# A change to a kernel

A Trainium2 kernel in Tile for eight cores. Each change is traced through the code before it is run; then its result is given, and at the end why.

## The inputs

From the reference program:

~~~python
kernel_name = 'mk_decoder_postln_d1_seqx_r4_e9d6dc'
~~~

The reference program's inputs, by name, type and shape, before any split over the cores:

~~~text
x: bfloat16 [8, 112, 256]
ctx_1024: bfloat16 [8, 375, 256]
L0_attn_qkv_w: bfloat16 [768, 256]
L0_attn_qkv_b: bfloat16 [768]
L0_attn_proj_w: bfloat16 [256, 256]
L0_attn_proj_b: bfloat16 [256]
L0_xattn_ln_gamma: bfloat16 [256]
L0_xattn_ln_beta: bfloat16 [256]
L0_xattn_w_q: bfloat16 [256, 1024]
L0_xattn_w_kv: bfloat16 [256, 2048]
L0_xattn_w_out: bfloat16 [1024, 256]
L0_xattn_b_out: bfloat16 [256]
L0_xattn_gate: bfloat16 [1]
L0_ffn_gate_w: bfloat16 [256, 8]
L0_ffn_ew1: bfloat16 [8, 256, 512]
L0_ffn_ew2: bfloat16 [8, 256, 512]
L0_ffn_ew3: bfloat16 [8, 512, 256]
L0_ffn_sw1: bfloat16 [256, 512]
L0_ffn_sw2: bfloat16 [256, 512]
L0_ffn_sw3: bfloat16 [512, 256]
~~~

## The kernel

This version passes the check below.

~~~python
import math
import numpy as np
import ml_dtypes
import concourse.bass as bass
import concourse.tile as tile
from concourse import mybir
from concourse.replica_groups import get_cc_xor_peer_info
BF = mybir.dt.bfloat16
F32 = mybir.dt.float32
F32R = mybir.dt.float32r
I32 = mybir.dt.int32
ACT = mybir.ActivationFunctionType
ALU = mybir.AluOpType
AX = mybir.AxisListType
ET = mybir.EngineType
EPS = 1e-5
LNEXP = "natural_log_exp_and_others"
SILU = "silu_and_others"
N = 112
HD = 16
KB = 125
P_CAP = 2.0**120
L_SCALE = 2.0**-64
RL_MAX = 35.0
RL_MIN = -80.0
O_MAX = 2.0**96
R_LIM = 1e30
def input_shard_spec():
    return {"ctx_1024": (("core_a", "core_b", "hbm"), None, None)}
def _consts():
    ident = np.eye(128, dtype=np.float32)
    perm = np.zeros((128, 160), np.float32)
    for t in range(2):
        for h in range(2):
            for d in range(16):
                r = h * 16 + d
                perm[t * 32 + r, t * 64 + r] = 1.0
                if d < 8:
                    perm[t * 32 + r + 8, t * 64 + 32 + r] = -1.0
                else:
                    perm[t * 32 + r - 8, t * 64 + 32 + r] = 1.0
    for i in range(32):
        perm[64 + i, 128 + i] = 1.0
    iota = np.tile(np.arange(8, dtype=np.float32)[None, :], (128, 1))
    inv = 1.0 / 10000.0 ** (np.arange(0, HD, 2, dtype=np.float32) / HD)
    fr = np.arange(N, dtype=np.float32)[:, None] * inv[None, :]
    emb = np.concatenate([fr, fr], axis=-1)
    cos = np.tile(np.cos(emb).T, (8, 1))
    sin = np.tile(np.sin(emb).T, (8, 1))
    m0 = ((np.arange(128) % 32) < 16).astype(np.float32)[:, None]
    cb = np.concatenate([ident, perm, iota], axis=1).astype(ml_dtypes.bfloat16)
    cf = np.concatenate([cos, sin, m0, 1.0 - m0], axis=1).astype(np.float32)
    return cb, cf
def kernel(tc, ins, outs):
    nc = tc.nc
    out = outs[0]
    cb_np, cf_np = _consts()
    cb_d = nc.inline_tensor(cb_np, name="cbf")
    cf_d = nc.inline_tensor(cf_np, name="cff")
    V, A, T, G = nc.vector, nc.scalar, nc.tensor, nc.gpsimd
    from contextlib import ExitStack
    with ExitStack() as es:
        P = es.enter_context(tc.tile_pool(name="main", bufs=1))
        PS = es.enter_context(tc.tile_pool(name="ps", bufs=1, space=bass.MemoryType.PSUM))
        psum = PS.tile([128, 8, 512], F32, name="psum")
        def bank(i, shape, dt=F32):
            ap = psum[0 : shape[0], i, :]
            if dt != F32:
                ap = ap.bitcast(dt)
            ap = ap[:, 0 : math.prod(shape[1:])]
            ax = "abcd"[: len(shape) - 1]
            if len(ax) > 1:
                ap = ap.rearrange(f"p ({' '.join(ax)}) -> p {' '.join(ax)}", **dict(zip(ax, shape[1:])))
            return ap
        def sb(shape, dt, nm, **kw):
            return P.tile(shape, dt, name=nm, **kw)
        x, ctx = ins["x"], ins["ctx_1024"]
        es.enter_context(
            tc.manual_schedule(engines={ET.PE, ET.Activation, ET.DVE, ET.Pool, ET.SP})
        )
        wz = sb([128, 512], BF, "wz")
        V.memset(wz[:], 0.0)
        ones = sb([128, 128], BF, "ones")
        V.memset(ones[:], 1.0)
        epsc = sb([128, 2], F32, "epsc")
        V.memset(epsc[:, 0:1], EPS)
        V.memset(epsc[:, 1:2], EPS * EPS / (1.0 + EPS))
        cb = sb([128, 296], BF, "cb")
        cf = sb([128, 226], F32, "cf")
        xs = sb([128, 7, 256], BF, "xs")
        xf = x.rearrange("b n d -> (b n) d").rearrange("(t p) d -> p t d", p=128)
        nc.sync.dma_start(out=xs[:, 0:2, :], in_=xf[:, 0:2, :])
        A.dma_start(out=cb[:], in_=cb_d[:, :])
        pid_s = nc.sync.partition_id()
        wqkv = sb([96, 256], BF, "wqkv")
        bqkv = sb([96, 1], BF, "bqkv")
        wv = ins["L0_attn_qkv_w"].rearrange("(s r) d -> s r d", s=3)
        bv = ins["L0_attn_qkv_b"].rearrange("(s r o) -> s r o", s=3, o=1)
        nc.sync.dma_start(out=wqkv[:], in_=wv[:, bass.ds(pid_s * 32, 32), :])
        A.dma_start(out=xs[:, 2:4, :], in_=xf[:, 2:4, :])
        A.dma_start(out=xs[:, 4:7, :], in_=xf[:, 4:7, :])
        nc.sync.dma_start(out=bqkv[:], in_=bv[:, bass.ds(pid_s * 32, 32), :])
        nc.sync.dma_start(out=cf[:], in_=cf_d[:, :])
        cx = sb([KB, 3, 256], BF, "cx")
        A.dma_start(out=cx[:], in_=ctx[0].rearrange("(p k) d -> p k d", k=3))
        wkv = sb([128, 2, 2048], BF, "wkv")
        wkv_r = ins["L0_xattn_w_kv"].rearrange("(k p) m -> p k m", p=128)
        nc.sync.dma_start(out=wkv[:, :, 0:1024], in_=wkv_r[:, :, 0:1024])
        nc.sync.dma_start(out=wkv[:, :, 1024:2048], in_=wkv_r[:, :, 1024:2048])
        every = sb([N, 8, 256], BF, "every")
        G.memset(every[:], 0.0)
        wp = sb([128, 2, 256], BF, "wp")
        G.dma_start(out=wp[:], in_=ins["L0_attn_proj_w"].rearrange("(k p) m -> p k m", p=128))
        pb = sb([N, 256], BF, "pb")
        G.dma_start(out=pb[:], in_=ins["L0_attn_proj_b"].rearrange("(o d) -> o d", o=1).to_broadcast([N, 256]))
        gb = sb([128, 2, 2], BF, "gb")
        G.dma_start(out=gb[:, 0, :], in_=ins["L0_xattn_ln_gamma"].rearrange("(k p) -> p k", p=128))
        G.dma_start(out=gb[:, 1, :], in_=ins["L0_xattn_ln_beta"].rearrange("(k p) -> p k", p=128))
        xc = sb([N, 256], BF, "xc")
        nc.sync.dma_start(out=xc[:], in_=x[bass.ds(pid_s, 1), :, :].rearrange("o n d -> (o n) d"))
        wq = sb([128, 2, 1024], BF, "wq")
        nc.sync.dma_start(out=wq[:], in_=ins["L0_xattn_w_q"].rearrange("(k p) m -> p k m", p=128))
        wo = sb([128, 8, 256], BF, "wo")
        wo_r = ins["L0_xattn_w_out"].rearrange("(q t r d) m -> t r d q m", t=2, r=2, d=64)
        for t in range(2):
            for r in range(2):
                nc.sync.dma_start(out=wo[t * 64 : (t + 1) * 64].rearrange("d (q r) m -> r d q m", r=2)[r], in_=wo_r[t, r])
        w1 = sb([128, 9, 2, 512], BF, "w1")
        w2 = sb([128, 9, 2, 512], BF, "w2")
        w3 = sb([128, 9, 4, 256], BF, "w3")
        nc.sync.dma_start(out=w1[:, 8], in_=ins["L0_ffn_sw1"].rearrange("(k p) m -> p k m", p=128))
        nc.sync.dma_start(out=w2[:, 8], in_=ins["L0_ffn_sw2"].rearrange("(k p) m -> p k m", p=128))
        nc.sync.dma_start(out=w3[:, 8], in_=ins["L0_ffn_sw3"].rearrange("(k p) m -> p k m", p=128))
        for e0 in range(0, 8, 2):
            for (w, nm) in ((w1, "L0_ffn_ew1"), (w2, "L0_ffn_ew2"), (w3, "L0_ffn_ew3")):
                nc.sync.dma_start(
                    out=w[:, e0 : e0 + 2],
                    in_=ins[nm][e0 : e0 + 2].rearrange("e (k p) m -> p e k m", p=128),
                )
        ident = cb[:, 0:128]
        perm = cb[0:96, 128:288]
        cosT = cf[:, 0:112]
        sinT = cf[:, 112:224]
        A.preload_act_table_set(LNEXP)
        vx = sb([KB, 3, 16, 65], BF, "vx")
        wpp = sb([128, 2, 16, 32], BF, "wpp")
        vv = sb([N, 8, 2, 32], BF, "vv")
        for q in range(2):
            G.tensor_copy(wpp[:, :, :, q * 16 : q * 16 + 16], wp[:].rearrange("p k (j d) -> p k j d", d=16))
        gt = sb([N, 1], BF, "gt")
        G.dma_start(out=gt[:], in_=ins["L0_xattn_gate"].rearrange("(o d) -> o d", o=1).to_broadcast([N, 1]))
        bo = sb([N, 256], BF, "bo")
        G.dma_start(out=bo[:], in_=ins["L0_xattn_b_out"].rearrange("(o d) -> o d", o=1).to_broadcast([N, 256]))
        gw = sb([128, 2, 8], BF, "gw")
        G.dma_start(out=gw[:], in_=ins["L0_ffn_gate_w"].rearrange("(k p) m -> p k m", p=128))
        G.memset(vx[:, :, :, 64:65], 1.0)
        xpb = sb([N, 256], F32, "xpb")
        G.tensor_tensor(xpb[:], xc[:], pb[:], op=ALU.add)
        gwr = sb([128, 2, 8], F32R, "gwr")
        G.tensor_copy(gwr[:], gw[:])
        identf = sb([N, N], F32, "identf")
        G.tensor_copy(identf[:], ident[0:N, 0:N])
        identr = sb([N, N], F32R, "identr")
        G.tensor_copy(identr[:], ident[0:N, 0:N])
        onesr = sb([N, 128], F32R, "onesr")
        G.tensor_copy(onesr[:], ones[0:N, :])
        iota8 = sb([N, 8], F32, "iota8")
        G.tensor_copy(iota8[:], cb[0:N, 288:296])
        gbf = sb([128, 2, 2], F32, "gbf")
        G.tensor_scalar(gbf[:, 0, :], gb[:, 0, :], (1.0 + EPS) ** -0.5, None, op0=ALU.mult)
        G.tensor_copy(gbf[:, 1, :], gb[:, 1, :])
        bad = sb([128, 30], BF, "bad")
        G.memset(bad[:], 0.0)
        dps = bank(5, [128, 512])
        def fill(n, c=512, p=None):
            d = dps if p is None else p
            for _ in range(n):
                T.matmul(d[:, d.shape[1] - c :], lhsT=wz[:, 0 : d.shape[0]], rhs=wz[:, 0:c], start=True, stop=True)
        fill(5)
        xT = sb([128, 2, 896], BF, "xT")
        for u in range(4):
            nt = 2 if u < 3 else 1
            pt = bank(u, [128, 2, 2, 128], BF)
            for j in range(nt):
                for k in range(2):
                    T.transpose(pt[:, k, j, :], xs[:, 2 * u + j, k * 128 : (k + 1) * 128], ident)
            o = xT[:, :, u * 256 : u * 256 + nt * 128].rearrange("p k (j t) -> p k j t", j=nt)
            if u % 2 == 0:
                V.tensor_copy(o, pt[:, :, 0:nt, :])
            else:
                A.copy(o, pt[:, :, 0:nt, :])
        wT = sb([128, 2, 160], BF, "wT")
        pw = [bank(4, [128, 160]), bank(0, [128, 160])]
        for k in range(2):
            T.matmul(pw[k][:], lhsT=wqkv[:, k * 128 : (k + 1) * 128], rhs=perm, start=True, stop=True)
        V.tensor_copy(wT[:, 0], pw[0][:])
        A.copy(wT[:, 1], pw[1][:])
        cT = sb([128, 2, 3, KB], BF, "cT")
        pc = bank(5, [128, 2, 3, 128], BF)
        for b in range(3):
            for k in range(2):
                T.transpose(pc[:, k, b, 0:KB], cx[:, b, k * 128 : (k + 1) * 128], ident[0:KB, 0:KB])
        bq = sb([128, 4], F32, "bq")
        pbq = bank(6, [128, 4])
        for g in range(4):
            for t in range(4):
                T.matmul(pbq[g * 32 : (g + 1) * 32, t : t + 1], lhsT=perm[:, t * 32 : (t + 1) * 32], rhs=bqkv[:], start=True, stop=True)
        A.copy(bq[:], pbq[:])
        A.copy(cT[:], pc[:, :, :, 0:KB])
        wpT = sb([128, 4, 256], F32R, "wpT")
        def wp_tr(a2, bk):
            pw4 = bank(bk, [128, 2, 256], BF)
            for a in (2 * a2, 2 * a2 + 1):
                for k in range(2):
                    T.transpose(pw4[:, a % 2, k * 128 : (k + 1) * 128], wpp[:, k, 4 * a : 4 * a + 4, :].rearrange("p j d -> p (j d)"), ident)
            return pw4
        def qk_proj(bk, col):
            p = bank(bk, [128, 224])
            for k in range(2):
                for g in range(4):
                    T.matmul(
                        p[g * 32 : (g + 1) * 32, :],
                        lhsT=wT[:, k, col : col + 32],
                        rhs=xT[:, k, g * 224 : (g + 1) * 224],
                        start=(k == 0),
                        stop=(k == 1),
                    )
            return p
        def b2(ap):
            return ap.rearrange("p (b n) -> p b n", b=2)
        rot = {}
        def rope_mul(p, t, o):
            r = sb([128, 224], F32, f"rt{t}{o}")
            tab = (cosT, sinT)[o]
            V.scalar_tensor_tensor(b2(r[:]), b2(p[:]), bq[:, 2 * t + o : 2 * t + o + 1], tab[:, None, :].to_broadcast([128, 2, 112]), op0=ALU.add, op1=ALU.mult)
            rot[t, o] = r
        qa_ = qk_proj(7, 0)
        qb_ = qk_proj(0, 32)
        ka_ = qk_proj(1, 64)
        kb_ = qk_proj(2, 96)
        rope_mul(qa_, 0, 0)
        rope_mul(qb_, 0, 1)
        rope_mul(ka_, 1, 0)
        q0 = sb([128, 224], F32, "q0")
        V.tensor_tensor(q0[:], rot[0, 0][:], rot[0, 1][:], op=ALU.add)
        rope_mul(kb_, 1, 1)
        kr = sb([128, 224], F32R, "kr")
        V.tensor_tensor(kr[:], rot[1, 0][:], rot[1, 1][:], op=ALU.add)
        wp0 = wp_tr(0, 6)
        A.activation(wpT[:, 0:2], wp0[:], ACT.Copy, scale=L_SCALE)
        qm = sb([128, 2, 224], F32R, "qm")
        for h in range(2):
            A.activation(qm[:, h, :], q0[:], ACT.Copy, scale=cf[:, 224 + h : 225 + h])
        pv = bank(3, [N, 8, 32])
        T.matmul(pv[:], lhsT=bqkv[:].to_broadcast([96, N]), rhs=perm[:, None, 128:160].to_broadcast([96, 8, 32]), start=True, stop=False)
        for b in range(8):
            for k in range(2):
                T.matmul(pv[:, b, :], lhsT=xT[:, k, b * N : (b + 1) * N], rhs=wT[:, k, 128:160], start=False, stop=(k == 1 and b == 7))
        pvr = pv[:].rearrange("p b (h d) -> p b h d", h=2)
        V.tensor_copy(vv[:, :, :, 0:16], pvr)
        V.tensor_tensor(vv[:, :, :, 16:32], pvr, vv[:, :, :, 0:16], op=ALU.subtract)
        wp1 = wp_tr(1, 5)
        kT = sb([128, 8, 375], BF, "kT")
        pks = {}
        def kevac(m, eng):
            if eng is A:
                A.copy(kT[:, m, :], pks[m][:])
            else:
                eng.tensor_copy(kT[:, m, :], pks[m][:])
        def kprep(m, bk, eng):
            pks[m] = bank(bk, [128, 375])
            for k in range(2):
                T.matmul(pks[m][:], lhsT=wkv[:, k, m * 128 : (m + 1) * 128], rhs=cT[:, k].rearrange("p b t -> p (b t)"), start=(k == 0), stop=(k == 1))
            if eng is not None:
                kevac(m, eng)
        def rfill(n, bk):
            fill(n, 512, bank(bk, [128, 512]))
        pvs = {}
        def vevac(b, hf, eng):
            o = vx[:, b, hf * 8 : hf * 8 + 8, 0:64]
            i_ = pvs[b, hf][:].rearrange("p (h d) -> p h d", h=8)
            if eng is A:
                A.copy(o, i_)
            else:
                eng.tensor_copy(o, i_)
        def vprep(b, hf, bk, eng):
            pvs[b, hf] = bank(bk, [KB, 512])
            for k in range(2):
                T.matmul(pvs[b, hf][:], lhsT=cT[:, k, b, :], rhs=wkv[:, k, 1024 + hf * 512 : 1536 + hf * 512], start=(k == 0), stop=(k == 1))
            if eng is not None:
                vevac(b, hf, eng)
        eg = sb([N, 1], F32, "eg")
        tg = sb([N, 1], F32, "tg")
        def gate_prep():
            eg1 = sb([N, 1], F32, "eg1")
            V.tensor_scalar(eg1[:], eg[:], 1.0, None, op0=ALU.add)
            eg2 = sb([N, 1], F32, "eg2")
            V.reciprocal(eg2[:], eg1[:])
            V.tensor_scalar(tg[:], eg2[:], -2.0, 1.0, op0=ALU.mult, op1=ALU.add)
        flag, tiles = {}, {}
        def chain(safe):
            sfx = "s" if safe else ""
            def t_(shape, dt, nm, **kw):
                if nm not in tiles or kw:
                    tiles[nm] = sb(shape, dt, nm + sfx, **kw)
                return tiles[nm]
            def diag(nm, p):
                dg = t_([N, 4, N], BF, p)
                V.tensor_tensor(dg[:], ident[0:N, None, 0:N].to_broadcast([N, 4, N]), nm[:, :, None].to_broadcast([N, 4, N]), op=ALU.mult)
                return dg
            def stats(r, nm):
                st = t_([N, 6], F32, f"st{nm}")
                V.bn_stats(st[:], r[:])
                ag = t_([N, 2], F32, f"ag{nm}")
                V.bn_aggr(ag[:], st[:])
                return ag
            def centered(r, ag, nm):
                c = t_([N, 256], BF, f"c{nm}")
                V.tensor_scalar(c[:], r[:], ag[:, 0:1], None, op0=ALU.subtract)
                return c
            def rstd_of(ag, eps, nm):
                rs = t_([N, 1], F32, f"rs{nm}")
                ln = t_([N, 1], F32, f"ln{nm}")
                A.activation(ln[:], ag[:, 1:2], ACT.Ln, bias=epsc[0:N, 0:1] if eps == EPS else epsc[0:N, 1:2])
                A.activation(rs[:], ln[:], ACT.Exp, scale=-0.5)
                return rs
            if safe:
                A.preload_act_table_set(LNEXP)
            pT = t_([N, 2, 8, 112], BF, "pT")
            sbank = [7, 0, 1, 6]
            def smatmul(st, g, start):
                for b in range(2):
                    T.matmul(st[:, :, b, :], lhsT=kr[g * 32 : (g + 1) * 32, b * N : (b + 1) * N], rhs=qm[g * 32 : (g + 1) * 32, :, b * N : (b + 1) * N], start=start, stop=(start or b == 1))
            po = None
            rl = t_([128, 2, 224], F32, "rl")
            rc = t_([128, 2, 224], F32, "rc")
            oT = t_([128, 4, 112], F32R, "oT")
            def pvhalf(f):
                for c in range(4):
                    rhs = pT[:, :, 4 * f : 4 * f + 4, :].rearrange("p h b (i a c) -> p c a h (b i)", a=4, c=4)
                    for a in range(4):
                        T.matmul(sm[c * 32 : (c + 1) * 32, a, :, 4 * f : 4 * f + 4, :].rearrange("p h b i -> p h (b i)"), lhsT=ones[0:N, 0:32], rhs=rhs[:, c, a], start=True, stop=True)
                for b in range(4 * f, 4 * f + 4):
                    for h in range(2):
                        pg = pT[:, h, b, :].rearrange("p (i a c) -> p c a i", a=4, c=4)
                        for c in range(4):
                            T.matmul(po[c * 32 : (c + 1) * 32, :, h, b, :], lhsT=vv[:, b, h, :], rhs=pg[:, c], start=True, stop=True)
            def lnhalf(f):
                smv = sm[:, :, :, 4 * f : 4 * f + 4, :].rearrange("p a h b i -> p a h (b i)")
                rlv = rl[:, f].rearrange("p (a h r) -> p a h r", a=4, h=2)
                A.activation(rlv, smv, ACT.Ln, scale=L_SCALE)
                A.activation(rc[:, f], rl[:, f], ACT.Exp, scale=-1.0)
            def ohalf(f):
                oTv = oT[:].rearrange("p a (h b i) -> p a h b i", h=2, b=8)[:, :, :, 4 * f : 4 * f + 4, :].rearrange("p a h b i -> p a h (b i)")
                pov = po[:, :, :, 4 * f : 4 * f + 4, :].rearrange("p a h b i -> p a h (b i)")
                V.tensor_tensor(oTv, pov, rc[:, f].rearrange("p (a h r) -> p a h r", a=4, h=2), op=ALU.mult)
            def expo(g, st):
                pg = pT[:, :, 2 * g : 2 * g + 2, :]
                A.activation(pg, st[:], ACT.Exp, scale=0.25)
                if not safe:
                    V.tensor_scalar(pg, pg, P_CAP, None, op0=ALU.min)
            if safe:
                for g in range(4):
                    s = bank(4 + g % 2, [N, 2, 2, 112])
                    for h in range(2):
                        for b in range(2):
                            T.matmul(s[:, h, b, :], lhsT=qm[g * 32 : (g + 1) * 32, h, b * N : (b + 1) * N], rhs=kr[g * 32 : (g + 1) * 32, b * N : (b + 1) * N], start=True, stop=True)
                    nm = t_([N, 4], BF, f"nma{g}")
                    V.tensor_reduce(nm[:], s[:].rearrange("p h b k -> p (h b) k"), axis=AX.X, op=ALU.max, negate=True)
                    dg = diag(nm, f"dga{g}")
                    st = bank(sbank[g], [N, 2, 2, 112])
                    T.matmul(st[:].rearrange("p h b n -> p (h b n)"), lhsT=ones[0:N, 0:N], rhs=dg[:].rearrange("p j n -> p (j n)"), start=True, stop=False)
                    smatmul(st, g, False)
                    expo(g, st)
                po = bank(2, [128, 4, 2, 8, 7])
                sm = bank(3, [128, 4, 2, 8, 7])
                for f in range(2):
                    pvhalf(f)
                    lnhalf(f)
                    ohalf(f)
            else:
                sts = [bank(sbank[g], [N, 2, 2, 112]) for g in range(4)]
                for b in range(2):
                    for g in range(4):
                        T.matmul(sts[g][:, :, b, :], lhsT=kr[g * 32 : (g + 1) * 32, b * N : (b + 1) * N], rhs=qm[g * 32 : (g + 1) * 32, :, b * N : (b + 1) * N], start=True, stop=True)
                kevac(1, V)
                kprep(2, 4, None)
                expo(0, sts[0])
                kprep(3, 7, None)
                expo(1, sts[1])
                kevac(2, V)
                po = bank(2, [128, 4, 2, 8, 7])
                sm = bank(3, [128, 4, 2, 8, 7])
                pvhalf(0)
                kprep(4, 0, None)
                expo(2, sts[2])
                expo(3, sts[3])
                kevac(3, V)
                lnhalf(0)
                pvhalf(1)
                kprep(5, 4, None)
                ohalf(0)
                lnhalf(1)
                A.activation(eg[:], gt[:], ACT.Exp, scale=2.0)
                A.activation(wpT[:, 2:4], wp1[:], ACT.Copy, scale=L_SCALE)
                kprep(6, 6, None)
                vprep(0, 0, 1, None)
                kevac(4, A)
                kevac(5, A)
                vevac(0, 0, A)
                ohalf(1)
                kevac(6, V)
            if not safe:
                rlf = rl[:].rearrange("p f n -> p (f n)")
                oTf = oT[:].rearrange("p a n -> p (a n)").bitcast(F32)
                fl = sb([128, 4, 448], F32, "fl")
                for c, (src, lim, op) in enumerate(((rlf, RL_MAX, ALU.is_le), (rlf, RL_MIN, ALU.is_ge), (oTf, O_MAX, ALU.is_le), (oTf, -O_MAX, ALU.is_ge))):
                    G.tensor_scalar(fl[:, c], src, lim, 0.0, op0=op, op1=ALU.is_equal)
                G.tensor_tensor(fl[:, 0:2], fl[:, 0:2], fl[:, 2:4], op=ALU.add)
                G.tensor_tensor(fl[:, 0], fl[:, 0], fl[:, 1], op=ALU.add)
                for n in (224, 112, 56, 28, 14):
                    G.tensor_tensor(fl[:, 0, 0:n], fl[:, 0, 0:n], fl[:, 0, n : 2 * n], op=ALU.add)
                G.tensor_copy(bad[:, 0:14], fl[:, 0, 0:14])
            pp = bank(3, [N, 256])
            for a in range(4):
                T.matmul(pp[:], lhsT=oT[:, a, :], rhs=wpT[:, a, :], start=(a == 0), stop=(a == 3))
            if not safe:
                vprep(1, 0, 4, A)
                kprep(7, 5, None)
                vprep(2, 0, 0, None)
                vprep(0, 1, 1, None)
            r1 = t_([N, 256], F32, "r1")
            V.tensor_tensor(r1[:], pp[:], xpb[:], op=ALU.add)
            ag1 = stats(r1, "1")
            rsn = rstd_of(ag1, EPS * EPS / (1.0 + EPS), "n")
            xn = t_([N, 256], BF, "xn")
            c1 = centered(r1, ag1, "1")
            V.tensor_scalar(xn[:], c1[:], rsn[:], None, op0=ALU.mult)
            if not safe:
                vevac(2, 0, A)
                kevac(7, V)
            xnT = t_([128, 2, N], BF, "xnT")
            for k in range(2):
                pxn = bank((2, 3)[k], [128, 128], BF)
                T.transpose(pxn[:, 0:N], xn[:, k * 128 : (k + 1) * 128], ident[0:N, 0:N])
                if k == 0:
                    A.activation(xnT[:, k, :], pxn[:, 0:N], ACT.Identity, scale=gbf[:, 0, k : k + 1], bias=gbf[:, 1, k : k + 1])
                else:
                    V.tensor_scalar(xnT[:, k, :], pxn[:, 0:N], gbf[:, 0, k : k + 1], gbf[:, 1, k : k + 1], op0=ALU.mult, op1=ALU.add)
            if not safe:
                vprep(1, 1, 7, None)
            rs1 = rstd_of(ag1, EPS, "1")
            qT = t_([128, 8, N], BF, "qT")
            if not safe:
                vevac(0, 1, V)
            for u in range(4):
                pq = bank((6, 4, 3, 2)[u], [128, 2, N])
                for m in range(2):
                    mm = 2 * u + m
                    for k in range(2):
                        T.matmul(pq[:, m, :], lhsT=wq[:, k, mm * 128 : (mm + 1) * 128], rhs=xnT[:, k, :], start=(k == 0), stop=(k == 1))
                if u % 2 == 0:
                    A.copy(qT[:, 2 * u : 2 * u + 2, :], pq[:])
                else:
                    V.tensor_copy(qT[:, 2 * u : 2 * u + 2, :], pq[:])
            if not safe:
                vevac(1, 1, V)
                gate_prep()
            rv = t_([N, 16, 1], F32, "rv")
            px = t_([KB, 4, 3, 4, N], BF, "px")
            ring = [0]
            sring = [0, 1, 2, 3]
            dgs = {}
            def smax(G_):
                hf, par = G_ // 2, G_ % 2
                r0 = par * 64
                nm = t_([N, 4], BF, f"nmx{G_}")
                for j in range(4):
                    s = bank(j, [N, 375])
                    T.matmul(s[:], lhsT=qT[r0 : r0 + 64, 4 * hf + j, :], rhs=kT[r0 : r0 + 64, 4 * hf + j, :], start=True, stop=True)
                    V.tensor_reduce(nm[:, j : j + 1], s[:], axis=AX.X, op=ALU.max, negate=True)
                dgs[G_] = diag(nm, f"dgx{G_}")
            def xst(hf, b):
                sts = []
                for par in range(2):
                    st = bank(ring[0] % 4, [KB, 4, N])
                    ring[0] += 1
                    sts.append(st)
                    if safe:
                        T.matmul(st[:], lhsT=ones[0:N, 0:KB], rhs=dgs[2 * hf + par][:], start=True, stop=False)
                for j in range(4):
                    for par in range(2):
                        r0 = par * 64
                        T.matmul(
                            sts[par][:, j, :],
                            lhsT=kT[r0 : r0 + 64, 4 * hf + j, b * KB : (b + 1) * KB],
                            rhs=qT[r0 : r0 + 64, 4 * hf + j, :],
                            start=not safe,
                            stop=(not safe or j == 3),
                        )
                for par in range(2):
                    A.activation(px[:, 2 * hf + par, b], sts[par][:], ACT.Exp, scale=0.125)
            pvos = {}
            def xpv(G_, blks):
                hf, par = G_ // 2, G_ % 2
                if G_ not in pvos:
                    pvos[G_] = bank((6, 4, 5, 7)[G_], [N, 4, 65])
                pvo = pvos[G_]
                for b in blks:
                    for j in range(4):
                        T.matmul(pvo[:, j, :], lhsT=px[:, G_, b, j, :], rhs=vx[:, b, hf * 8 + 2 * j + par, :], start=(b == 0 and j == 0), stop=(b == 2 and j == 3))
                if 2 not in blks:
                    return
                V.reciprocal(rv[:, 4 * G_ : 4 * G_ + 4, :], pvo[:, :, 64:65])
                ob = t_([N, 4, 64], BF, f"ob{G_}")
                V.tensor_tensor(ob[:], pvo[:, :, 0:64], rv[:, 4 * G_ : 4 * G_ + 4, :].to_broadcast([N, 4, 64]), op=ALU.mult)
                return ob
            def xtr(G_, ob, eng=None):
                pot = bank((6, 4, 0, 1)[G_], [128, 2, 128], BF)
                for k in range(2):
                    T.transpose(pot[:, k, 0:N], ob[:, 2 * k : 2 * k + 2, :].rearrange("p j d -> p (j d)"), ident[0:N, 0:N])
                ot = t_([128, 2, N], BF, f"ot{G_}")
                if eng is A:
                    A.copy(ot[:], pot[:, :, 0:N])
                else:
                    V.tensor_copy(ot[:], pot[:, :, 0:N])
                return ot
            def xout(G_, ot):
                hf, par = G_ // 2, G_ % 2
                for k in range(2):
                    T.matmul(pout[:], lhsT=ot[:, k, :], rhs=wo[:, (2 * hf + k) * 2 + par, :], start=(G_ == 0 and k == 0), stop=(G_ == 3 and k == 1))
            def xwo(G_, ob):
                xout(G_, xtr(G_, ob))
            if safe:
                for G_ in range(4):
                    smax(G_)
            xst(0, 0)
            xst(0, 1)
            if not safe:
                vprep(2, 1, 5, V)
            x1 = t_([N, 256], F32, "x1")
            V.tensor_scalar(x1[:], r1[:], ag1[:, 0:1], rs1[:], op0=ALU.subtract, op1=ALU.mult)
            xb1 = t_([N, 256], F32, "xb1")
            V.scalar_tensor_tensor(xb1[:], bo[:], tg[:], x1[:], op0=ALU.mult, op1=ALU.add)
            xst(0, 2)
            xpv(0, (0,))
            xpv(1, (0,))
            xst(1, 0)
            xpv(0, (1,))
            xpv(1, (1,))
            xst(1, 1)
            ob0 = xpv(0, (2,))
            ob1 = xpv(1, (2,))
            xst(1, 2)
            xpv(2, (0,))
            xpv(3, (0,))
            xpv(2, (1,))
            ob2 = xpv(2, (2,))
            xpv(3, (1,))
            ob3 = xpv(3, (2,))
            ot0 = xtr(0, ob0, A)
            ot1 = xtr(1, ob1, A)
            ot2 = xtr(2, ob2, A)
            pout = bank(6, [N, 256])
            xout(0, ot0)
            ot3 = xtr(3, ob3)
            xout(1, ot1)
            xout(2, ot2)
            xout(3, ot3)
            if not safe:
                rvf = rv[:].rearrange("p h o -> p (h o)")
                hi = sb([N, 16], F32, "hi")
                G.tensor_scalar(hi[:], rvf, R_LIM, None, op0=ALU.is_le)
                lo = sb([N, 16], F32, "lo")
                G.tensor_scalar(lo[:], rvf, 1.0 / R_LIM, None, op0=ALU.is_ge)
                ok = sb([N, 16], F32, "ok")
                G.tensor_tensor(ok[:], hi[:], lo[:], op=ALU.mult)
                G.tensor_scalar(bad[0:N, 14:30], ok[:], 0.0, None, op0=ALU.is_equal)
            r2 = t_([N, 256], F32, "r2")
            V.scalar_tensor_tensor(r2[:], pout[:], tg[:], xb1[:], op0=ALU.mult, op1=ALU.add)
            ag2 = stats(r2, "2")
            rs2 = rstd_of(ag2, EPS, "2")
            A.preload_act_table_set(SILU)
            if not safe:
                d = bank(0, [128, 512])
                fill(7, 512, d)
            x2b = t_([N, 256], BF, "x2b")
            c2 = centered(r2, ag2, "2")
            V.tensor_scalar(x2b[:], c2[:], rs2[:], None, op0=ALU.mult)
            px2 = bank(7, [128, 2, 128], BF)
            x2T = t_([128, 2, N], BF, "x2T")
            for k in range(2):
                T.transpose(px2[:, k, 0:N], x2b[:, k * 128 : (k + 1) * 128], ident[0:N, 0:N])
            V.tensor_copy(x2T[:], px2[:, :, 0:N])
            x2 = t_([N, 256], F32, "x2")
            V.tensor_scalar(x2[:], r2[:], ag2[:, 0:1], rs2[:], op0=ALU.subtract, op1=ALU.mult)
            x2R = t_([128, 2, N], F32R, "x2R")
            we = t_([N, 8], F32, "we")
            def gate_tr():
                px2f = bank(6, [128, 2, N])
                for k in range(2):
                    T.transpose(px2f[:, k, :], x2[:, k * 128 : (k + 1) * 128], identf[:])
                A.copy(x2R[:], px2f[:])
            def gate_top(plg):
                lg = t_([N, 8], F32, "lg")
                V.tensor_copy(lg[:], plg[:])
                m8 = t_([N, 8], F32, "m8")
                V.max(m8[:], lg[:])
                i8 = t_([N, 8], mybir.dt.uint32, "i8")
                V.max_index(i8[:], m8[:], lg[:])
                dd = t_([N, 1], F32, "dd")
                V.tensor_tensor(dd[:], m8[:, 0:1], m8[:, 1:2], op=ALU.subtract)
                i8f = t_([N, 8], F32, "i8f")
                V.tensor_copy(i8f[:], i8[:])
                return i8f, dd
            def gate_w(i8f, th):
                p12 = t_([N, 2], F32, "p12")
                (V if safe else G).tensor_scalar(p12[:, 0:1], th[:], 0.5, 0.5, op0=ALU.mult, op1=ALU.add)
                (V if safe else G).tensor_scalar(p12[:, 1:2], th[:], -0.5, 0.5, op0=ALU.mult, op1=ALU.add)
                wa = t_([N, 8], F32, "wa")
                (V if safe else G).tensor_scalar(wa[:], iota8[:], i8f[:, 0:1], p12[:, 0:1], op0=ALU.is_equal, op1=ALU.mult)
                wb = t_([N, 8], F32, "wb")
                (V if safe else G).tensor_scalar(wb[:], iota8[:], i8f[:, 1:2], p12[:, 1:2], op0=ALU.is_equal, op1=ALU.mult)
                (V if safe else G).tensor_tensor(we[:], wa[:], wb[:], op=ALU.add)
            order = [8] + list(range(8))
            if safe:
                tiles.pop("sg")
                tiles.pop("hh")
                tiles.pop("accn")
            hhs = {}
            acc = [x2]
            def up(i, mid=None):
                e = order[i]
                parts = [(0, 4)] if i < 8 else [(0, 2), (2, 4)]
                sg = t_([128, 4, N], BF, "sg", bufs=2)
                hh = t_([128, 4, N], BF, "hh", bufs=4)
                for (p, (m0, m1)) in enumerate(parts):
                    xu = x2w[:, i - 7] if i >= 7 else x2T
                    bk = (i + p) % 3
                    h1 = bank(bk, [128, m1 - m0, N])
                    h2 = bank(3 + bk, [128, m1 - m0, N])
                    for (h_, w_, x_) in ((h1, w1, x2T), (h2, w2, xu)):
                        for m in range(m0, m1):
                            for k in range(2):
                                T.matmul(h_[:, m - m0, :], lhsT=w_[:, e, k, m * 128 : (m + 1) * 128], rhs=x_[:, k, :], start=(k == 0), stop=(k == 1))
                    A.activation(sg[:, m0:m1], h1[:], ACT.Silu)
                    if mid is not None:
                        mid()
                    V.tensor_tensor(hh[:, m0:m1], h2[:], sg[:, m0:m1], op=ALU.mult)
                hhs[i] = hh
            x2w = t_([128, 2, 2, N], BF, "x2w")
            def gate_bc():
                dgw = t_([N, 2, 128], F32R, "dgw")
                V.tensor_tensor(dgw[:], ident[0:N, None, :].to_broadcast([N, 2, 128]), we[:, 6:8, None].to_broadcast([N, 2, 128]), op=ALU.mult)
                return dgw
            def gate_x(dgw, bk):
                pwb = bank(bk, [128, 320])
                pw_ = pwb[:, 0:256].rearrange("p (e t) -> p e t", e=2)
                T.matmul(pw_, lhsT=onesr[:], rhs=dgw[:], start=True, stop=True)
                if not safe:
                    T.matmul(pwb[0:1, 256:286], lhsT=ones[:, 0:1], rhs=bad[:], start=True, stop=True)
                V.tensor_tensor(x2w[:], x2T[:, None, :, :].to_broadcast([128, 2, 2, N]), pw_[:, :, None, 0:N].to_broadcast([128, 2, 2, N]), op=ALU.mult)
                return pwb
            def down_mm(i):
                pe = bank(6 + i % 2, [N, 256])
                for k in range(4):
                    T.matmul(pe[:], lhsT=hhs[i][:, k, :], rhs=w3[:, order[i], k, :], start=(k == 0), stop=(k == 3))
                return pe
            def down_acc(i, pe):
                e = order[i]
                na = t_([N, 256], F32, "accn", bufs=2) if i < 6 else t_([N, 256], F32R, "accr")
                if e == 8:
                    V.tensor_tensor(na[:], pe[:], acc[0][:], op=ALU.add)
                else:
                    V.scalar_tensor_tensor(na[:], pe[:], we[:, e : e + 1], acc[0][:], op0=ALU.mult, op1=ALU.add)
                acc[0] = na
            def down(i):
                down_acc(i, down_mm(i))
            up(0)
            gate_tr()
            up(1)
            plg = bank(7, [N, 8])
            for k in range(2):
                T.matmul(plg[:], lhsT=x2R[:, k, :], rhs=gwr[:, k, :], start=(k == 0), stop=(k == 1))
            i8f, dd = gate_top(plg)
            up(2)
            th = t_([N, 1], F32, "th")
            A.activation(th[:], dd[:], ACT.Tanh, scale=0.5)
            down(0)
            gate_w(i8f, th)
            up(3)
            pe1 = down_mm(1)
            up(4)
            down_acc(1, pe1)
            dgw = gate_bc()
            down(2)
            up(5)
            down(3)
            pwb = gate_x(dgw, 1)
            if not safe:
                fs = sb([1, 1], F32, "fs")
                V.tensor_reduce(fs[:], pwb[0:1, 256:286], axis=AX.X, op=ALU.add)
                fi = sb([1, 1], I32, "fi")
                V.tensor_copy(fi[:], fs[:])
                flag["fi"] = fi
            up(6)
            down(4)
            up(7)
            down(5)
            up(8)
            down(6)
            A.preload_act_table_set(LNEXP)
            pe = bank(7, [N, 256])
            for i in (7, 8):
                for k in range(4):
                    T.matmul(pe[:], lhsT=hhs[i][:, k, :], rhs=w3[:, order[i], k, :], start=(i == 7 and k == 0), stop=False)
            T.matmul(pe[:], lhsT=identr[:], rhs=acc[0][:], start=False, stop=True)
            acc[0] = pe
            if not safe:
                flag["r"] = nc.values_load(
                    flag["fi"][:],
                    engines=[ET.PE, ET.Activation, ET.DVE],
                    min_val=0,
                    max_val=100000,
                    skip_runtime_bounds_check_because="a count of rows, only compared with zero",
                )
            ag3 = stats(acc[0], "3")
            rs3 = rstd_of(ag3, EPS, "3")
            c3 = centered(acc[0], ag3, "3")
            V.tensor_scalar(y[:], c3[:], rs3[:], None, op0=ALU.mult)
        kprep(0, 4, A)
        kprep(1, 2, None)
        y = sb([N, 256], BF, "y")
        chain(False)
        with tc.If(flag["r"] > 0, preferred_fallthrough_block=False):
            chain(True)
        parts = ((1, 6), (6, 8))
        with tc.collective(replica_groups=[list(range(8))], shared_outs=[every[:]], sems=2) as cc:
            for arm in tc.SwitchCoreId([ET.Pool], n=128):
                r = arm.logical % 8
                if r == 0:
                    cc.wait_entry_barrier(synchronizes=[])
                    for sem, (a, b) in zip(cc.sems, parts):
                        total = sum(bin(get_cc_xor_peer_info(arm.logical ^ q, q).peer_dma_mask).count("1") for q in range(a, b))
                        cc.wait_inc(sem, total, acquire=[every[:, a:b]])
                else:
                    to = get_cc_xor_peer_info(arm.logical, r)
                    cc.remote_dma(
                        every[:, r, :],
                        y[:],
                        remote_sem=[sem for sem, (a, b) in zip(cc.sems, parts) if a <= r < b][0],
                        pid=to.peer_pid,
                        routing_id=to.peer_routing_id,
                        dma_engine_mask=to.peer_dma_mask,
                    )
        nc.sync.dma_start(out=out[0], in_=y[:])
        for eng, (a, b) in zip((nc.sync, A), parts):
            eng.dma_start(out=out[a:b].rearrange("b n d -> n b d"), in_=every[:, a:b, :])
~~~

## The check

Each version is built for the chip and then run in the instruction-level simulator with its race detector on. The run must end, and the outputs must be finite and agree with the reference within bounds. A version can fail by a data race, a semaphore race, a deadlock, NaN or inf, wrong values, a read of memory that it has not written, or a refusal by the build. The simulator fills memory that was never written with NaN and refuses most reads of bytes that still belong to an earlier tile. Tile gives a tile its slot at its first write; tiles of one tag take their slots in the order in which the code first writes them, while other ready work may be reordered; a deadlock over slots is found when the kernel is built.

## Change 1, to the kernel above

~~~diff
--- before.py
+++ after.py
@@ -113,9 +113,10 @@
         G.dma_start(out=wp[:], in_=ins["L0_attn_proj_w"].rearrange("(k p) m -> p k m", p=128))
         pb = sb([N, 256], BF, "pb")
         G.dma_start(out=pb[:], in_=ins["L0_attn_proj_b"].rearrange("(o d) -> o d", o=1).to_broadcast([N, 256]))
-        gb = sb([128, 2, 2], BF, "gb")
-        G.dma_start(out=gb[:, 0, :], in_=ins["L0_xattn_ln_gamma"].rearrange("(k p) -> p k", p=128))
-        G.dma_start(out=gb[:, 1, :], in_=ins["L0_xattn_ln_beta"].rearrange("(k p) -> p k", p=128))
+        gbc = sb([N, 256], BF, "gbc")
+        G.dma_start(out=gbc[:], in_=ins["L0_xattn_ln_gamma"].rearrange("(o d) -> o d", o=1).to_broadcast([N, 256]))
+        brow = sb([1, 256], BF, "brow")
+        G.dma_start(out=brow[:], in_=ins["L0_xattn_ln_beta"].rearrange("(o d) -> o d", o=1))
         xc = sb([N, 256], BF, "xc")
         nc.sync.dma_start(out=xc[:], in_=x[bass.ds(pid_s, 1), :, :].rearrange("o n d -> (o n) d"))
         wq = sb([128, 2, 1024], BF, "wq")
@@ -155,6 +156,8 @@
         G.dma_start(out=gw[:], in_=ins["L0_ffn_gate_w"].rearrange("(k p) m -> p k m", p=128))
         G.memset(vx[:, :, :, 64:65], 1.0)
         xpb = sb([N, 256], F32, "xpb")
+        gam = sb([N, 256], F32, "gam")
+        G.tensor_scalar(gam[:], gbc[:], (1.0 + EPS) ** -0.5, None, op0=ALU.mult)
         G.tensor_tensor(xpb[:], xc[:], pb[:], op=ALU.add)
         gwr = sb([128, 2, 8], F32R, "gwr")
         G.tensor_copy(gwr[:], gw[:])
@@ -166,9 +169,6 @@
         G.tensor_copy(onesr[:], ones[0:N, :])
         iota8 = sb([N, 8], F32, "iota8")
         G.tensor_copy(iota8[:], cb[0:N, 288:296])
-        gbf = sb([128, 2, 2], F32, "gbf")
-        G.tensor_scalar(gbf[:, 0, :], gb[:, 0, :], (1.0 + EPS) ** -0.5, None, op0=ALU.mult)
-        G.tensor_copy(gbf[:, 1, :], gb[:, 1, :])
         bad = sb([128, 30], BF, "bad")
         G.memset(bad[:], 0.0)
         dps = bank(5, [128, 512])
@@ -318,6 +318,11 @@
                 c = t_([N, 256], BF, f"c{nm}")
                 V.tensor_scalar(c[:], r[:], ag[:, 0:1], None, op0=ALU.subtract)
                 return c
+            def scale_tr(p, c, rs, nm, start):
+                dg = t_([N, N], BF, f"dgr{nm}")
+                V.tensor_scalar(dg[:], ident[0:N, 0:N], rs[:], None, op0=ALU.mult)
+                for k in range(2):
+                    T.matmul(p[:, k, :], lhsT=c[:, k * 128 : (k + 1) * 128], rhs=dg[:], start=(start and k == 0), stop=(k == 1))
             def rstd_of(ag, eps, nm):
                 rs = t_([N, 1], F32, f"rs{nm}")
                 ln = t_([N, 1], F32, f"ln{nm}")
@@ -433,20 +438,16 @@
             V.tensor_tensor(r1[:], pp[:], xpb[:], op=ALU.add)
             ag1 = stats(r1, "1")
             rsn = rstd_of(ag1, EPS * EPS / (1.0 + EPS), "n")
-            xn = t_([N, 256], BF, "xn")
-            c1 = centered(r1, ag1, "1")
-            V.tensor_scalar(xn[:], c1[:], rsn[:], None, op0=ALU.mult)
-            if not safe:
-                vevac(2, 0, A)
+            c1 = t_([N, 256], BF, "c1")
+            V.scalar_tensor_tensor(c1[:], r1[:], ag1[:, 0:1], gam[:], op0=ALU.subtract, op1=ALU.mult)
+            xnT = t_([128, 2, N], BF, "xnT")
+            pxn = bank(2, [128, 2, N])
+            for k in range(2):
+                T.matmul(pxn[:, k, :], lhsT=brow[0:1, k * 128 : (k + 1) * 128], rhs=ones[0:1, 0:N], start=(k == 0), stop=False)
+            scale_tr(pxn, c1, rsn, "1", False)
+            if not safe:
                 kevac(7, V)
-            xnT = t_([128, 2, N], BF, "xnT")
-            for k in range(2):
-                pxn = bank((2, 3)[k], [128, 128], BF)
-                T.transpose(pxn[:, 0:N], xn[:, k * 128 : (k + 1) * 128], ident[0:N, 0:N])
-                if k == 0:
-                    A.activation(xnT[:, k, :], pxn[:, 0:N], ACT.Identity, scale=gbf[:, 0, k : k + 1], bias=gbf[:, 1, k : k + 1])
-                else:
-                    V.tensor_scalar(xnT[:, k, :], pxn[:, 0:N], gbf[:, 0, k : k + 1], gbf[:, 1, k : k + 1], op0=ALU.mult, op1=ALU.add)
+            V.tensor_copy(xnT[:], pxn[:])
             if not safe:
                 vprep(1, 1, 7, None)
             rs1 = rstd_of(ag1, EPS, "1")
@@ -459,7 +460,7 @@
                     mm = 2 * u + m
                     for k in range(2):
                         T.matmul(pq[:, m, :], lhsT=wq[:, k, mm * 128 : (mm + 1) * 128], rhs=xnT[:, k, :], start=(k == 0), stop=(k == 1))
-                if u % 2 == 0:
+                if u % 2 == 1:
                     A.copy(qT[:, 2 * u : 2 * u + 2, :], pq[:])
                 else:
                     V.tensor_copy(qT[:, 2 * u : 2 * u + 2, :], pq[:])
@@ -584,14 +585,11 @@
             if not safe:
                 d = bank(0, [128, 512])
                 fill(7, 512, d)
-            x2b = t_([N, 256], BF, "x2b")
             c2 = centered(r2, ag2, "2")
-            V.tensor_scalar(x2b[:], c2[:], rs2[:], None, op0=ALU.mult)
-            px2 = bank(7, [128, 2, 128], BF)
+            px2 = bank(7, [128, 2, N])
             x2T = t_([128, 2, N], BF, "x2T")
-            for k in range(2):
-                T.transpose(px2[:, k, 0:N], x2b[:, k * 128 : (k + 1) * 128], ident[0:N, 0:N])
-            V.tensor_copy(x2T[:], px2[:, :, 0:N])
+            scale_tr(px2, c2, rs2, "2", True)
+            V.tensor_copy(x2T[:], px2[:])
             x2 = t_([N, 256], F32, "x2")
             V.tensor_scalar(x2[:], r2[:], ag2[:, 0:1], rs2[:], op0=ALU.subtract, op1=ALU.mult)
             x2R = t_([128, 2, N], F32R, "x2R")
~~~

### Trace

1. Hunks in order.
- Hunk 1: `gb` [128,2,2] goes. `gbc` [112,256] bf16 (gamma broadcast) and `brow` [1,256] bf16 (beta) arrive by DMA on the Pool queue.
- Hunk 2: `gam` [112,256] fp32 is made on Pool from `gbc`.
- Hunk 3: `gbf` goes.
- Hunk 4: new helper `scale_tr`, with tiles `dgr1` and `dgr2` [112,112] bf16 and two matmuls into a passed bank.
- Hunk 5: `xn` goes; `c1` becomes a `scalar_tensor_tensor`; `pxn` is bank 2, [128,2,112] fp32, instead of banks 2 and 3 in bf16; the `xnT` evacuation becomes one Vector copy; the lines around `vevac(2, 0, A)` and `kevac(7, V)` are rewritten.
- Hunk 6: the parity of the `qT` evacuation flips.
- Hunk 7: `x2b` goes; `px2` is bank 7 in fp32, filled by `scale_tr`.

2. Are `gbc`, `brow` and `gam` written before use, and legal? `G.dma_start(out=gbc[:]...)` and `G.dma_start(out=brow[:]...)` write both tiles whole, with no dtype change if the parameters are bf16, as the existing `pb` load of the same form assumes. `gam` is written whole from `gbc` by a Pool `tensor_scalar`, SBUF to SBUF. Its reader is the Vector `c1` instruction, which names the same tile, so the dependency is visible. No reader of `gb` or `gbf` survives: the only ones were the two `xnT` evacuations, both deleted.

3. Is the new `c1` legal and right? `V.scalar_tensor_tensor(c1[:], r1[:], ag1[:, 0:1], gam[:], op0=ALU.subtract, op1=ALU.mult)` has SBUF operands, all starting at partition 0, with an fp32 pointer scalar. It gives (r1 − mean)·gamma·(1+EPS)^-0.5. The old path applied that gamma factor after the transpose; in the new one it sits on the free axis, where d lies, so the column matching holds.

4. Does the bank 2 group accumulate properly? The issue order is: beta k=0 with start=True, beta k=1 with start=False, then `scale_tr(..., False)` for k=0 and k=1 with start=False. The first matmul clears the bank's bits over all four quadrants (M=128) and writes columns 0..111. Beta k=1 writes columns 112..223; by the Trainium skill's PSUM page, a matmul without `first_mm` overwrites where the bit is clear. Those columns then have set bits. `scale_tr` k=0 and k=1 add to them. The group fits in 224 fp32 columns, 896 bytes of a 2 KiB bank.

5. Is the orientation right? Out[d,n] = Σ_m c[m,d]·dg[m,n], with dg[m,n] = rs[m] on the diagonal. That is c[n,d]·rs[n], the scaled transpose. The beta term is brow[d]·1. K is 112 and 1 respectively, M=128, N=112, all bf16 operands. The result matches the removed transpose followed by gamma and beta, apart from rounding.

6. Is bank 2 free? In the fast chain its previous use is `po`, read by `ohalf(0)` and `ohalf(1)` on Vector. Their output `oT` feeds `pp`, then `r1`, `ag1`, `rsn`; both matmul groups write the same PSUM tile that those Vector reads named, so the write-after-read is tracked. Later `pq` for u=3 uses bank 2 after the copy into `xnT`, which is its own input. Closed by that data dependence.

7. Bank 7 in hunk 7: `scale_tr(px2, c2, rs2, "2", True)` starts only on k=0; k=1 with start=False meets bits that the k=0 clear left clear in columns 112..223 and overwrites. `V.tensor_copy(x2T[:], px2[:])` takes both halves. The previous tenant of bank 7 is `pvos[3]`, consumed through `ob3` before `pout`, which leads to `r2`. Correct.

8. The parity flip: u=0 and u=2 go to Vector, u=1 and u=3 to Scalar. All four slices of `qT`, 0:2, 2:4, 4:6 and 6:8, are still written. Banks 6, 4, 3, 2 are distinct.

9. Now the removed evacuation. The old text was

`if not safe: vevac(2, 0, A); kevac(7, V)`.

The new text keeps only `kevac(7, V)`. Is `vevac(2, 0, ...)` issued anywhere else? The V-side calls run as follows: `vprep(0, 0, 1, None)` with `vevac(0, 0, A)`; `vprep(1, 0, 4, A)`, self-evacuating; `vprep(2, 0, 0, None)`, not self-evacuating; `vprep(0, 1, 1, None)` with `vevac(0, 1, V)`; `vprep(1, 1, 7, None)` with `vevac(1, 1, V)`; `vprep(2, 1, 5, V)`. For (b=2, hf=0) the matmuls fill bank 0 and `eng` is None, so `if eng is not None: vevac(b, hf, eng)` does nothing. No added line of the diff restores it.

10. What bytes stay unwritten? `vevac(2, 0)` would write `vx[:, 2, 0:8, 0:64]`. Other writers of `vx`: `G.memset(vx[:, :, :, 64:65], 1.0)` covers only column 64, and the remaining evacuations cover (0,0), (1,0), (0,1), (1,1), (2,1). So 125 partitions × 8 heads × 64 columns of `vx` have no writer. The pool has `bufs=1` and a distinct name per tile, so no earlier tile of the same tag leaves data there.

11. Who reads them? `xpv(0, (2,))` has G_=0, hf=0, par=0, b=2; for j=0 its operand is `vx[:, 2, 0, :]`, for j=3 `vx[:, 2, 6, :]`. `xpv(1, (2,))` reads heads 1, 3, 5, 7. These are on the unconditional path of `chain(False)`. Meanwhile `xst(0, 0)` begins with ring 0 and overwrites bank 0, so the computed values are lost as well.

12. Consequence if the read proceeds: the operand is NaN fill; `pvo[:, j, 0:64]` is NaN while column 64, the sum of ones, stays finite, so `rv` passes the `R_LIM` test and the flag need not notice. `ob0` goes to `ot0`, `pout`, `r2`, and so to every row of `y`. The safe chain reads the same `vx`, so it cannot mend this.

13. Space: additions are about 512+512+1024+448 bytes per partition, against about 1072 removed. Growth is small.

14. Weighing: the new scaling, beta and transpose arithmetic closes. The missing `vevac(2, 0, A)` is certain on every schedule, and the first thing met is the matmul of `xpv(0, (2,))` reading `vx` bytes that nothing wrote. A non-finite value downstream is the same fault seen later, and is the second candidate for how it is reported. Forecast: failure by a read of never-written memory.

Verdict before the run: it reads memory that it has not written, or goes out of bounds (chance of passing: 2 in 100).

### Result

The version read memory that it had not written, or went out of bounds.

~~~text
concourse.bass_interp.WorkerFailure: Worker process crashed during simulation: 1 (exit code 1), 2 (exit code 1), 3 (exit code 1), 4 (exit code 1), 5 (exit code 1), 6 (exit code 1), 7 (exit code 1), 8 (exit code 1)
Worker 1 raised RuntimeError: Attempt to read data for sbuf tensor vx_167 (id: 27) accessed memory that's partially uninitialized
(The other workers' errors are in this exception's `raised`, and on stderr.)
~~~

## Trying a fix

Step 9 of the trace found this fault, and steps 10 and 11 its bytes and reader: the tensor `vx_167` of the message is the tile `vx`, left unwritten at block 2, heads 0 to 7, by the dropped `vevac(2, 0, A)`. A repair that uses the values computed in bank 0 has to evacuate it before `xst(0, 0)` refills it.

~~~diff
--- before.py
+++ after.py
@@ -447,4 +447,5 @@
             scale_tr(pxn, c1, rsn, "1", False)
             if not safe:
+                vevac(2, 0, A)
                 kevac(7, V)
             V.tensor_copy(xnT[:], pxn[:])
~~~

The restored copy reads bank 0 after `vprep(2, 0, 0, None)` and before `xst(0, 0)`, so all six blocks of `vx` are written. It sits on Scalar behind the `rsn` activations, as before. The remaining risk is what the first fault hid: bf16 rounding of `rsn` in `dgr1` and `rs2` in `dgr2`, and the mixed accumulation in bank 2 with one-row beta matmuls. These look sound within bounds. Chance of passing: 82 in 100.

The patched version passed the check.

The run confirms that the restored `vevac(2, 0, A)` removes the refused read, and that the rest of change 1 then stays within bounds; it was not run on a chip. The patch cures the fault and adds no order beyond what the kernel had before the change. It gives up no part of the change, and no other block lacks its evacuation. The parity flip and the other hunks were not tested alone.

## Why change 1 failed

The rule comes from the check and the message: a matmul's read of SBUF bytes never written is refused. A call with `eng` None leaves its evacuation to a later line, and before the change the deleted `vevac(2, 0, A)` was that line for bank 0.

A chip would be harmed too (not run): the code sends whatever lies in those bytes through `pvo` and `pout` into `y`, while the computed values are overwritten in bank 0.

The trace in hindsight. Steps 9 to 11 decided it.

Step 2 is false in "the only ones were the two xnT evacuations": those read `gbf`. `gb` was read by the two Pool instructions that made `gbf`, also deleted, so its conclusion stands.

Step 10 is false in "a distinct name per tile": `sg`, `hh` and `accn` are each allocated several times under one name. `vx` is allocated once under its own name, so the conclusion stands.

Step 13 is false in "about 1072 removed": `gb` 8, `gbf` 16, `xn` 512 and `x2b` 512 give 1048 bytes per partition before padding. The added 2496 is right.

The patched version keeps the new transpose, beta and parity code, so the check also accepts what steps 3 to 8 closed. The NaN path of step 12 was not reached, since the read was refused first. Step 2 assumed bf16 parameters, as the list of inputs gives them.

To carry over. When a rewritten block also held interleaved calls for other data, list each removed call and find where it is reissued; for an evacuation left to a later line by `None`, check that its destination still has a writer before the first read.
